# A change to a kernel

A Trainium2 kernel in raw Bass. Each change is traced through the code before it is run; then its result is given, and at the end why.

## The inputs

From the reference program:

~~~python
kernel_name = 'mk_cond_seq_d2_seqx_r4_5a461b'
~~~

The reference program's inputs, by name, type and shape:

~~~text
x: float32 [2, 1024, 256]
itok_B_0_7: int32 [2]
condB_safetyscore: float32 [2]
L0_cond_Wi: float32 [8, 256, 1024]
L0_cond_bi: float32 [8, 1024]
L0_cond_Wo: float32 [8, 1024, 256]
L0_cond_bo: float32 [8, 256]
L0_cond_gamma: float32 [8, 256]
L0_cond_beta: float32 [8, 256]
L1_cond_U: float32 [256, 32]
L1_cond_V: float32 [256, 32]
L1_cond_safety_bias: float32 [256]
L1_cond_gate_w1: float32 [64, 256]
L1_cond_gate_b1: float32 [64]
L1_cond_gate_w2: float32 [1, 64]
L1_cond_gate_b2: float32 [1]
L1_cond_resp_w: float32 [256, 32]
L1_cond_resp_b: float32 [256]
~~~

## The kernel

This version passes the check below. Parts that the changes do not touch are left out, as marked.

~~~python
from contextlib import ExitStack
import concourse.bass as bass
from concourse import mybir
P = 128
F32 = mybir.dt.float32
F32R = mybir.dt.float32r
I32 = mybir.dt.int32
ALU = mybir.AluOpType
ACT = mybir.ActivationFunctionType
AX_X = mybir.AxisListType.X
B, S, H = 2, 1024, 256
E, F = 8, 1024
R = 32
GH = 64
BT = 512
NB = B * S // BT
BPS = NB // B
TB = BT // P
TPS = S // P
NT = B * TPS
KH = H // P
# ... lines 22 to 27 stand in the diff
                    gate_w1, gate_b1, gate_w2, gate_b2, resp_w, resp_b, out):
    x_v = x.rearrange("b (n p) h -> p (b n) h", p=P)
    out_v = out.rearrange("b (n p) h -> p (b n) h", p=P)
    Wi_rows = Wi.rearrange("e h i -> (e h) i")
    Wo_rows = Wo.rearrange("e i h -> (e i) h")
    bi_rows = bi.rearrange("e (a p) -> (e a) p", p=P)
    with ExitStack() as ctx:
        def sb(name, shape, dt=F32):
            return ctx.enter_context(nc.sbuf_tensor(name, shape, dt))
        def bank(name):
            return ctx.enter_context(nc.psum_tensor(name, [P, 512], F32))
        def sem(name):
            return ctx.enter_context(nc.semaphore(name))
        xr = sb("xr", [P, NT, H])
        xT_hi = sb("xT_hi", [P, 2, KH, BT], F32R)
        xT_lo = sb("xT_lo", [P, 2, KH, BT], F32R)
        wi_raw = sb("wi_raw", [P, KH, F])
        wo_raw = sb("wo_raw", [P, NI, H])
        wi_hi = sb("wi_hi", [P, B, KH, F], F32R)
        wi_lo = sb("wi_lo", [P, B, KH, F], F32R)
        wo_hi = sb("wo_hi", [P, B, NI, H], F32R)
        wo_lo = sb("wo_lo", [P, B, NI, H], F32R)
        hf = sb("hf", [P, UPB, BT])
# ... lines 51 to 57 stand in the diff
        biT = sb("biT", [P, B * NI])
        bn6 = sb("bn6", [P, NT, 6])
        mv = sb("mv", [P, NT, 2])
        ve = sb("ve", [P, NT])
        rstd = sb("rstd", [P, NT])
        idx = sb("idx", [1, B], I32)
        ident = sb("ident", [P, P])
# ... lines 65 to 68 left out
        UV = sb("UV", [P, 2, KH, R])
        rw = sb("rw", [P, KH, R])
        UT = sb("UT", [R, H])
        rwT = sb("rwT", [R, H])
        mask = sb("mask", [2 * R, R])
        eye2 = sb("eye2", [2 * R, R])
        gram = sb("gram", [2 * R, R])
        gs = sb("gs", [2 * R, 2 * R])
        gs_row = sb("gs_row", [2 * R, 2, 2 * R])
# ... lines 78 to 83 stand in the diff
        gs_rn = sb("gs_rn", [2 * R, 1])
        Ln = sb("Ln", [2 * R, R])
        LnT = sb("LnT", [2 * R, R])
        gw_sb = sb("gw_sb", [2 * R, R])
        uo_top = sb("uo_top", [R, R])
        urep = sb("urep", [P, KH, 3, R])
        vtv = sb("vtv", [R, 3, R])
        ur = sb("ur", [R, H])
        g_hi = sb("g_hi", [P, H], F32R)
        resp_rhs = sb("resp_rhs", [P, H], F32R)
        bias_raw = sb("bias_raw", [P, H])
# ... lines 95 to 101 stand in the diff
        w2c = sb("w2c", [GH, 1])
        w2rep = sb("w2rep", [GH, P])
        b2c = sb("b2c", [P, 1])
        b2h = sb("b2h", [P, 1])
# ... lines 106 to 108 left out
        h1 = sb("h1", [GH, B])
        act_t = sb("act_t", [P, B])
        act_s = sb("act_s", [P, B])
        strength = sb("strength", [P, B])
        up = [bank(f"up{i}") for i in range(UPB)]
        dn = [bank(f"dn{i}") for i in range(2)]
        tp = [bank(f"tp{i}") for i in range(2)]
        misc = bank("misc")
        idx_in = sem("idx_in")
        x_in = [sem(f"x_in{i}") for i in range(NB)]
# ... lines 119 to 126 left out
        out_done = sem("out_done")
# ... lines 128 to 135 left out
        tx_lo = sem("tx_lo")
        th_done = sem("th_done")
        th_out = sem("th_out")
# ... lines 139 to 149 left out
        gelu_done = sem("gelu_done")
        hlo_done = sem("hlo_done")
        down_done = sem("down_done")
        r_done = sem("r_done")
# ... lines 154 to 160 left out
        hs_done = sem("hs_done")
        key_done = sem("key_done")
        row_done = sem("row_done")
        f_done = sem("f_done")
        gsu_done = sem("gsu_done")
        alg_pe = sem("alg_pe")
        alg_dve = sem("alg_dve")
        rhs_dve = sem("rhs_dve")
        pj_done = sem("pj_done")
        pj_hi = sem("pj_hi")
        pj_lo = sem("pj_lo")
# ... lines 172 to 190 stand in the diff
        def wo_cut(t, b, c):
            return t[:, b, c * KCUT:(c + 1) * KCUT, :]
        @block.sync
        def _(sp):
            sp.dma_start(idx[:], itok.rearrange("(a n) -> a n", a=1)).then_inc(idx_in, 16)
            sp.dma_start(xr[:, 0:TB, :], x_v[:, 0:TB, :]).then_inc(x_in[0], 16)
            sp.dma_start(UV[:, 0, :, :], U.rearrange("(k p) r -> p k r", p=P)).then_inc(uv_in, 16)
            sp.wait_ge(idx_in, 16)
            e = [sp.value_load(idx[0:1, b:b + 1], min_val=0, max_val=E - 1) for b in range(B)]
            def wi_of(b):
                return Wi_rows[bass.ds(e[b] * H, H), :].rearrange("(k p) i -> p k i", p=P)
            def wo_of(b):
                return Wo_rows[bass.ds(e[b] * F, F), :].rearrange("(k p) h -> p k h", p=P)
            def rows_of(b):
                for j, src in enumerate((bo, gamma, beta)):
                    sp.dma_start(rows3[0:1, b, j, :], src[bass.ds(e[b], 1), :]).then_inc(rows_in[b], 16)
            for c in range(WC):
                cut = slice(c * WCUT, (c + 1) * WCUT)
                sp.dma_start(wi_raw[:, :, cut], wi_of(0)[:, :, cut]).then_inc(wi_in[c], 16)
                if c == 0:
                    for b in range(B):
                        sp.dma_start(bi_sb[b * NI:(b + 1) * NI, :],
                                     bi_rows[bass.ds(e[b] * NI, NI), :]).then_inc(bi_in, 16)
            rows_of(0)
            sp.dma_start(wo_raw[:], wo_of(0)).then_inc(wo_in[0], 16)
            sp.dma_start(xr[:, TB:2 * TB, :], x_v[:, TB:2 * TB, :]).then_inc(x_in[1], 16)
            sp.dma_start(w1_sb[:], gate_w1).then_inc(gate_in, 16)
            sp.dma_start(b1c[:], gate_b1.rearrange("(n a) -> n a", a=1)).then_inc(gate_in, 16)
            sp.dma_start(w2c[:], gate_w2.rearrange("a n -> n a")).then_inc(gate_in, 16)
            sp.dma_start(b2c[:], gate_b2.rearrange("(a n) -> a n", a=1).to_broadcast([P, 1])).then_inc(gate_in, 16)
            sp.dma_start(sc_sb[:], score.rearrange("(a n) -> a n", a=1).to_broadcast([P, B])).then_inc(gate_in, 16)
            sp.dma_start(rw[:], resp_w.rearrange("(k p) r -> p k r", p=P)).then_inc(rw_in, 16)
            rows_of(1)
            sp.wait_ge(consts, 3)
            for j, src in enumerate((resp_b, safety_bias, resp_b, safety_bias)):
                sp.dma_start(bias_raw[96 + j:97 + j, :],
                             src.rearrange("(a n) -> a n", a=1)).then_inc(bias_in, 16)
            sp.wait_ge(wi0_hi, WC)
            sp.wait_ge(wi0_lo, WC)
            sp.dma_start(wi_raw[:], wi_of(1)).then_inc(wi_in[WC], 16)
            for i in range(2, NB):
                sp.dma_start(xr[:, i * TB:(i + 1) * TB, :],
                             x_v[:, i * TB:(i + 1) * TB, :]).then_inc(x_in[i], 16)
            sp.wait_ge(wo0_hi, WC)
# ... lines 235 to 249 stand in the diff
            g = nc.gpsimd
            count = {}
            def finish(ins, done=pool_seq):
                count[done.name] = count.get(done.name, 0) + 1
                ins.then_inc(done, 1)
                pool.wait_ge(done, count[done.name])
            finish(g.memset(ident[:], 0.0))
            finish(g.affine_select(out=ident[:], in_=ident[:], compare_op=ALU.not_equal, fill=1.0, base=0,
                                   pattern=[[-1, P]], channel_multiplier=1), consts)
            finish(g.memset(below[:], 1.0))
# ... lines 260 to 265 stand in the diff
            def gs_factor(i):
                pool.wait_ge(row_done, i + 1)
                d = gs_row[:, i % 2, i:i + 1]
                finish(g.tensor_tensor(gs_n[:, i:i + 1], d, half_pos[0:2 * R, :], ALU.pow))
                finish(g.tensor_scalar(gs_ne[:, i:i + 1], gs_n[:, i:i + 1], GS_EPS, None, ALU.add))
                finish(g.tensor_tensor(gs_f[:, i:i + 1], gs_ne[:, i:i + 1], neg_two[0:2 * R, :],
                                       ALU.pow), f_done)
            def wo_lo_part(b, c, hi_done, n, done):
                pool.wait_ge(hi_done, n)
                finish(g.tensor_tensor(wo_cut(wo_lo, b, c), wo_raw[:, c * KCUT:(c + 1) * KCUT, :],
                                       wo_cut(wo_hi, b, c).bitcast(F32), ALU.subtract), done)
            def wi_lo_part(c):
                pool.wait_ge(w1_hi, c + 1)
                finish(g.tensor_tensor(wi_cut(wi_lo, 1, c), wi_raw[:, :, c * WCUT:(c + 1) * WCUT],
                                       wi_cut(wi_hi, 1, c).bitcast(F32), ALU.subtract), wi1_lo_p)
            def spread_rows(b):
                pool.wait_ge(rows_in[b], 48)
                finish(g.partition_broadcast(bc3[:, b, :, :].rearrange("p j h -> p (j h)"),
                                             rows3[0:1, b, :, :].rearrange("p j h -> p (j h)")), bc_done)
            def add_bo(d):
                if d % TB == 0:
                    pool.wait_ge(tx_done, KH * (d // TB + 1))
                finish(g.tensor_tensor(xr[:, d, :], xr[:, d, :], bc3[:, d // TPS, 0, :], ALU.add), xb_done)
# ... lines 289 to 305 stand in the diff
                            wo_lo_part(0, c, wo0_hi, c + 1, wo0_lo_p)
                        elif it == 6:
                            add_bo(1)
                            add_bo(2)
# ... lines 310 to 326 stand in the diff
            nc.scalar.activation(act_t[:, 0:1], ident[:, 0:1], ACT.Gelu)
            act.dma_start(UV[:, 1, :, :], V.rearrange("(k p) r -> p k r", p=P)).then_inc(uv_in, 16)
# ... lines 329 to 339 stand in the diff
                act.wait_ge(up_done, u + 1)
                if u >= UPB:
                    act.wait_ge(hlo_done, u - UPB + 1)
                bias = biT[:, b * NI + it:b * NI + it + 1]
                nc.scalar.activation(hf[:, u % UPB, :], up[u % UPB][:], ACT.Gelu, bias=bias)
                nc.scalar.activation(h_hi[:, it, :], up[u % UPB][:], ACT.Gelu, bias=bias)\
                  .then_inc(gelu_done, 1)
            def w1_part(n):
                m, c = divmod(n, WC)
                if m == 0:
                    act.wait_ge(wi_in[WC], 16)
                    o, raw = wi_cut(wi_hi, 1, c), wi_raw[:, :, c * WCUT:(c + 1) * WCUT]
                else:
# ... lines 353 to 367 stand in the diff
                nc.scalar.activation(wi_cut(wi_hi, 0, c), wi_raw[:, :, c * WCUT:(c + 1) * WCUT],
                                     ACT.Copy).then_inc(wi0_hi, 1)
            tx_evac(0, 0)
# ... lines 371 to 374 left out
            nc.scalar.activation(biT[:], misc[:, 0:B * NI], ACT.Copy).then_inc(setup_act, 1)
            act.wait_ge(setup_act, 1)
            for blk in range(NB):
                for it in range(NI):
# ... lines 379 to 386 stand in the diff
                if blk == 0:
                    act.wait_ge(gate_in, 80)
                    nc.scalar.activation(mod_t[:], sc_sb[:], ACT.Tanh, scale=0.5).then_inc(gate_act, 1)
                    act.wait_ge(setup_pe, 2)
                    nc.scalar.activation(w1T[:].rearrange("p k n -> p (k n)"), misc[:, 0:KH * GH],
                                         ACT.Copy).then_inc(setup_act, 1)
                    act.wait_ge(setup_pe, 3)
                    nc.scalar.activation(UT[:], misc[0:R, 0:H], ACT.Copy)
                    nc.scalar.activation(rwT[:], misc[0:R, H:2 * H], ACT.Copy).then_inc(setup_act, 1)
# ... lines 396 to 410 stand in the diff
            seq = [0]
            def link(ins):
                seq[0] += 1
                ins.then_inc(dve_seq, 1)
                dve.wait_ge(dve_seq, seq[0])
            def tx_rest(blk, k):
                dve.wait_ge(tx_hi, KH * blk + k + 1)
                v.tensor_tensor(xT_lo[:, blk % 2, k, :], tp[k][:],
                                xT_hi[:, blk % 2, k, :].bitcast(F32), ALU.subtract).then_inc(tx_lo, 1)
            def wi_rest(b, c, done):
                v.tensor_tensor(wi_cut(wi_lo, b, c), wi_raw[:, :, c * WCUT:(c + 1) * WCUT],
                                wi_cut(wi_hi, b, c).bitcast(F32), ALU.subtract).then_inc(done, 1)
            def wo_rest(b, c, done):
                v.tensor_tensor(wo_cut(wo_lo, b, c), wo_raw[:, c * KCUT:(c + 1) * KCUT, :],
                                wo_cut(wo_hi, b, c).bitcast(F32), ALU.subtract).then_inc(done, 1)
            def gs_spread(i):
                if i < R:
                    if i > 0:
                        dve.wait_ge(gsu_done, i)
                    v.stream_shuffle(gs_row[:, i % 2, i:], gs[:, i:], [i] * R).then_inc(row_done, 1)
            def gs_keys(i):
                if i + 1 < R:
                    dve.wait_ge(f_done, i + 1)
                    v.scalar_tensor_tensor(out=gs_c[:, i:i + 1], in0=gs[:, i:i + 1],
                                           scalar=gs_f[:, i:i + 1], in1=mask[:, i:i + 1],
                                           op0=ALU.mult, op1=ALU.mult).then_inc(key_done, 1)
            def gs_eliminate(i):
                if i + 1 < R:
                    cols = slice(i + 1, R + i + 1)
                    dve.wait_ge(key_done, i + 1)
                    v.scalar_tensor_tensor(out=gs[:, cols], in0=gs_row[:, i % 2, cols],
                                           scalar=gs_c[:, i:i + 1], in1=gs[:, cols],
                                           op0=ALU.mult, op1=ALU.subtract, reverse1=True)\
                     .then_inc(gsu_done, 1)
            def gs_step(i):
                gs_keys(i)
                gs_eliminate(i)
                gs_spread(i + 1)
            def h_low(u):
                dve.wait_ge(gelu_done, u + 1)
                v.tensor_tensor(h_lo[:, u % NI, :], hf[:, u % UPB, :],
                                h_hi[:, u % NI, :].bitcast(F32), ALU.subtract).then_inc(hlo_done, 1)
            def ln_sum(d):
                dve.wait_ge(xb_done, d + 1)
                dve.wait_ge(down_done, d + 1)
                v.tensor_tensor(xr[:, d, :], dn[d % 2][:, 0:H], xr[:, d, :], ALU.add).then_inc(r_done, 1)
            def ln_partial(d):
                dve.wait_ge(r_done, d + 1)
                v.bn_stats(bn6[:, d, :], xr[:, d, :]).then_inc(bn_done, 1)
# ... lines 460 to 462 left out
            def ln_guard(d):
                dve.wait_ge(mv_done, d + 1)
                v.tensor_scalar(ve[:, d:d + 1], mv[:, d, 1:2], LN_EPS, None, ALU.add).then_inc(stat_done, 1)
            def ln_gamma(d):
                dve.wait_ge(mv_done, d + 1)
                v.scalar_tensor_tensor(out=xr[:, d, :], in0=xr[:, d, :], scalar=mv[:, d, 0:1],
                                       in1=bc3[:, d // TPS, 1, :], op0=ALU.subtract, op1=ALU.mult)\
                 .then_inc(y_done, 1)
            def ln_beta(d):
                dve.wait_ge(y_done, d + 1)
                dve.wait_ge(rstd_done, d + 1)
# ... lines 474 to 493 stand in the diff
                rows = slice(q * R, (q + 1) * R)
                v.tensor_copy(mask[rows, :], below[rows, rows])
                v.tensor_copy(eye2[rows, :], ident[rows, rows])
                v.tensor_copy(gs[rows, R:2 * R], ident[rows, rows])
            link(v.tensor_tensor(row_t[96:P, 0:1], ident[96:P, 96:97], ident[96:P, 97:98], ALU.add))
            link(v.tensor_tensor(row_m[96:P, :], ident[96:P, 98:99], ident[96:P, 99:100], ALU.add))
            link(v.tensor_tensor(row_w[96:P, :], row_t[96:P, 0:1], row_m[96:P, :], ALU.subtract))
            dve.wait_ge(gram_pe, 1)
            v.tensor_copy(gram[:], dn[0][0:2 * R, 0:R])
            link(v.tensor_copy(gs[:, 0:R], dn[0][0:2 * R, 0:R]))
# ... lines 504 to 508 left out
            gs_step(0)
            for blk in range(NB):
                for it in range(NI):
                    u = blk * NI + it
# ... lines 513 to 520 stand in the diff
                        c = it - 2
                        v.tensor_copy(wo_cut(wo_hi, 0, c), wo_raw[:, c * KCUT:(c + 1) * KCUT, :])\
                         .then_inc(wo0_hi, 1)
                    h_low(u)
                    if blk == 0 and it >= NI - WD:
                        c = it - (NI - WD) + WC - WD
                        dve.wait_ge(wo0_hi, c + 1)
                        wo_rest(0, c, wo0_lo_d)
                    if blk >= 1 and it == 0:
                        ln_beta(blk * TB - 1)
                    if blk == 1 and it in (1, 3):
                        c = WC - WD + it // 2
                        dve.wait_ge(w1_hi, c + 1)
                        wi_rest(1, c, wi1_lo_d)
                    if blk == BPS and it in (1, 4):
# ... lines 536 to 552 stand in the diff
                    v.tensor_copy(w2rep[:], w2c[:].to_broadcast([GH, P]))
# ... lines 554 to 592 stand in the diff
                        v.scalar_tensor_tensor(out=resp_rhs[96:P, :], in0=bias_raw[96:P, :],
                                               scalar=row_m[96:P, :], in1=g_hi[96:P, :].bitcast(F32),
# ... lines 595 to 640 stand in the diff
                if u >= UPB:
                    pe.wait_ge(gelu_done, u - UPB + 1)
                cut = slice(it * P, (it + 1) * P)
                parts = [(wi_hi, xT_hi), (wi_lo, xT_hi), (wi_hi, xT_lo)]
                for k in range(KH):
                    for n, (w, xs) in enumerate(parts):
                        if it == 0:
                            pe.wait_ge(tx_lo if xs is xT_lo else tx_hi, KH * blk + k + 1)
                        if blk == 0 and k == 0 and xs is xT_hi:
                            pe.wait_ge(wi0_lo if w is wi_lo else wi0_hi, it * WC // NI + 1)
                        if blk == BPS and it == 0 and k == 0 and n == 0:
                            pe.wait_ge(wi1_lo_p, WC - WD)
                            pe.wait_ge(wi1_lo_d, WD)
                        last = nc.tensor.matmul(up[u % UPB][:], w[:, b, k, cut], xs[:, s, k, :],
                                                start=(k == 0 and n == 0),
                                                stop=(k == KH - 1 and n == len(parts) - 1))
                last.then_inc(up_done, 1)
            def down_tile(d):
                blk, t = divmod(d, TB)
                b = blk // BPS
                if d >= 2:
                    pe.wait_ge(r_done, d - 1)
                cut = slice(t * P, (t + 1) * P)
                new_wo = t == 0 and blk in (0, BPS)
                parts = [(h_hi, wo_hi), (h_lo, wo_hi), (h_hi, wo_lo)] if new_wo else \
                        [(h_hi, wo_hi), (h_hi, wo_lo), (h_lo, wo_hi)]
                if t == 0:
                    order = [(k, part) for part in parts for k in range(NI)]
                else:
                    order = [(k, part) for k in range(NI) for part in parts]
                for n, (k, (h, w)) in enumerate(order):
                    if t == 0:
                        pe.wait_ge(hlo_done if h is h_lo else gelu_done, blk * NI + k + 1)
                    if new_wo:
# ... lines 675 to 678 left out
                        elif w is wo_hi:
                            pe.wait_ge(w1_hi, WC + c + 1)
                        elif blk == 0:
# ... lines 682 to 684 left out
                    last = nc.tensor.matmul(dn[d % 2][:, 0:H], h[:, k, cut], w[:, b, k, :],
                                            start=(n == 0), stop=(n == len(order) - 1))
                    if blk == 3:
# ... lines 688 to 752 stand in the diff
            x_transposes(0, 0)
            pe.wait_ge(uv_in, 32)
            for m in range(2):
                for k in range(KH):
                    last = nc.tensor.matmul(dn[0][m * R:(m + 1) * R, 0:R], UV[:, m, k, :], UV[:, m, k, :],
                                            start=(k == 0), stop=(k == KH - 1))
            last.then_inc(gram_pe, 1)
            x_transposes(0, 1)
            pe.wait_ge(bi_in, 32)
            nc.tensor.transpose(misc[:, 0:B * NI], bi_sb[:], ident[0:B * NI, 0:B * NI])\
              .then_inc(setup_pe, 1)
# ... lines 764 to 771 stand in the diff
                for t in range(TB):
                    if blk == 0 and t == 1:
                        pe.wait_ge(gate_in, 80)
                        pe.wait_ge(setup_act, 1)
                        for k in range(KH):
                            last = nc.tensor.transpose(misc[:, k * GH:(k + 1) * GH],
                                                       w1_sb[:, k * P:(k + 1) * P], ident[0:GH, 0:GH])
                        last.then_inc(setup_pe, 1)
                    if blk == 0 and t == 2:
                        pe.wait_ge(rw_in, 16)
                        pe.wait_ge(setup_act, 2)
                        for k in range(KH):
                            nc.tensor.transpose(misc[0:R, k * P:(k + 1) * P], UV[:, 0, k, :], ident[:])
                        for k in range(KH):
# ... lines 786 to 808 stand in the diff
        "L1_cond_resp_b"]
def kernel(**inputs):
    import numpy as _np
# ... lines 812 to 820 left out
    out = nc.dram_tensor("out_0", (B, S, H), _mybir.dt.float32, kind="ExternalOutput").ap()
# ... lines 822 to 824 left out
~~~

## The check

Each version is built for the chip and then run in the instruction-level simulator with its race detector on. The run must end, and the outputs must be finite and agree with the reference within bounds. A version can fail by a data race, a semaphore race, a deadlock, NaN or inf, wrong values, a read of memory that it has not written, or a refusal by the build. The simulator fills memory that was never written with NaN and refuses most reads of bytes that still belong to an earlier tile. The race detector takes semaphore waits and drains, with what follows from them, as order. Queue order serves between TensorE's matmuls and transposes, except in the row-tile case below; on another engine it does not order a compute instruction's write after an earlier compute instruction's read, whatever the distance. It also counts as data races, when nothing orders them, two engines on one PSUM bank and 32-partition quadrant, reads included; two matmuls from different row tiles of one tiling mode into one bank and quadrant; and two Pool instructions in which different Q7 cores both read or both write the same 16 partitions, the cores being counted from each operand's start partition. A wait on an engine's compute instruction covers its earlier compute instructions. Most reads of SBUF or PSUM bytes last written under another tensor's name are refused, padding included.

## Change 1, to the kernel above

~~~diff
--- before.py
+++ after.py
@@ -22,6 +22,9 @@
 NI = F // P
 WC = 4
 UPB = 3
+GROUPS = tuple((b * TB, TB) for b in range(NB - 1)) + ((NT - 4, 2), (NT - 2, 2))
+PROJ_ORDER = (0, 1, 3, 2, 4)
+RESP_ORDER = (0, 2, 4, 6, NT - 4, NT - 8, NT - 6, NT - 2)
 LN_EPS = 1e-12
 GS_EPS = 1e-8
 def cond_seq_kernel(nc, x, itok, score, Wi, bi, Wo, bo, gamma, beta, U, V, safety_bias,
@@ -51,7 +54,7 @@
         h_hi = sb("h_hi", [P, NI, BT], F32R)
         h_lo = sb("h_lo", [P, NI, BT], F32R)
         hsT = sb("hsT", [P, NB, KH, BT])
-        hs_sum = sb("hs_sum", [P, NB, KH])
+        hs_sum = sb("hs_sum", [P, len(GROUPS), KH])
         rows3 = sb("rows3", [1, B, 3, H])
         bc3 = sb("bc3", [P, B, 3, H])
         bi_sb = sb("bi_sb", [B * NI, P])
@@ -78,6 +81,8 @@
         gs_n = sb("gs_n", [2 * R, R])
         gs_ne = sb("gs_ne", [2 * R, R])
         gs_f = sb("gs_f", [2 * R, R])
+        ones = sb("ones", [P, 1])
+        scaled = sb("scaled", [P, 2, H])
         gs_c = sb("gs_c", [2 * R, R])
         gs_d = sb("gs_d", [2 * R, R])
         gs_dn = sb("gs_dn", [2 * R, 1])
@@ -95,7 +100,7 @@
         row_w = sb("row_w", [P, 1])
         row_m = sb("row_m", [P, 1])
         row_t = sb("row_t", [P, 2])
-        proj = sb("proj", [P, NB, BT], F32R)
+        proj = sb("proj", [P, NT * P], F32R)
         w1_sb = sb("w1_sb", [GH, H])
         w1T = sb("w1T", [P, KH, GH])
         b1c = sb("b1c", [GH, 1])
@@ -172,19 +177,25 @@
         z_done = sem("z_done")
         g_act = sem("g_act")
         str_done = sem("str_done")
+        sum_pe = sem("sum_pe")
+        sum_dve = sem("sum_dve")
         fin_pe = sem("fin_pe")
         fin_dve = sem("fin_dve")
+        fin_act = sem("fin_act")
+        fin_pool = sem("fin_pool")
         dve_seq = sem("dve_seq")
         pool_seq = sem("pool_seq")
         block = ctx.enter_context(nc.Block())
         WCUT = F // WC
         KCUT = NI // WC
         WD = 2
-        resp_banks = [up[2], dn[0], dn[1]]
+        resp_banks = [up[2], misc, up[2], misc, up[2], misc, dn[0], dn[1]]
+        POOL_PAIR = len(RESP_ORDER) - 2
+        gate_banks = [misc, tp[1]]
         WARM = 10
-        GS_UNITS = ((0, 2, 4, 6), (0, 2, 3, 5, 6), (0, 2, 3, 5, 6), (0, 2, 3, 5, 6))
-        gs_places = [(0, -1)] + [(blk, place) for blk in range(NB)
-                                 for place in GS_UNITS[blk] + tuple(range(NI, NI + TB))]
+        GS_BLOCK = tuple(("up", it) for it in range(0, NI, 2)) + (("turn", 0),) \
+            + tuple(("down", t) for t in range(TB))
+        gs_places = [(0, "start", 0)] + [(blk,) + place for blk in range(NB) for place in GS_BLOCK]
         gs_at = {place: i for i, place in enumerate(gs_places) if i < R}
         def wi_cut(t, b, c):
             return t[:, b, :, c * WCUT:(c + 1) * WCUT]
@@ -235,15 +246,15 @@
             sp.wait_ge(wo0_lo_d, WD)
             sp.wait_ge(wo0_lo_p, WC - WD)
             sp.dma_start(wo_raw[:], wo_of(1)).then_inc(wo_in[1], 16)
-            n = 0
-            for d in range(0, TPS, 2):
-                sp.wait_ge(fin_dve, d + 2)
+            for j, d in enumerate(RESP_ORDER):
+                if j == POOL_PAIR:
+                    continue
+                sp.wait_ge(fin_dve, j + 1 - (j > POOL_PAIR))
                 sp.dma_start(out_v[:, d:d + 2, :], xr[:, d:d + 2, :]).then_inc(out_done, 16)
-                n += 16
-            for d in range(TPS, NT):
-                sp.wait_ge(fin_dve, d + 1)
-                sp.dma_start(out_v[:, d, :], xr[:, d, :]).then_inc(out_done, 16)
-                n += 16
+            d = RESP_ORDER[POOL_PAIR]
+            sp.wait_ge(fin_pool, 1)
+            sp.dma_start(out_v[:, d:d + 2, :], xr[:, d:d + 2, :]).then_inc(out_done, 16)
+            n = 16 * len(RESP_ORDER)
             sp.wait_ge(out_done, n)
         @block.gpsimd
         def _(pool):
@@ -260,6 +271,7 @@
             finish(g.affine_select(out=below[:], in_=below[:], compare_op=ALU.is_gt, fill=0.0, base=0,
                                    pattern=[[-1, P]], channel_multiplier=1), consts)
             finish(g.memset(half_pos[:], 0.5))
+            finish(g.memset(ones[:], 1.0))
             finish(g.memset(half_neg[:], -0.5))
             finish(g.memset(neg_two[:], -2.0))
             finish(g.memset(bias_raw[:], 0.0), consts)
@@ -289,17 +301,17 @@
             def inv_std(d):
                 pool.wait_ge(stat_done, d + 1)
                 finish(g.tensor_tensor(rstd[:, d:d + 1], ve[:, d:d + 1], half_neg[:], ALU.pow), rstd_done)
-            def gs_next(blk, place):
-                i = gs_at.get((blk, place), R)
+            def gs_next(blk, phase, n):
+                i = gs_at.get((blk, phase, n), R)
                 if i + 1 < R:
                     gs_factor(i + 1)
             gs_factor(0)
-            gs_next(0, -1)
+            gs_next(0, "start", 0)
             spread_rows(0)
             add_bo(0)
             for blk in range(NB):
                 for it in range(NI):
-                    gs_next(blk, it)
+                    gs_next(blk, "up", it)
                     if blk == 0:
                         if it in (3, 5):
                             c = (it - 3) // 2
@@ -310,17 +322,21 @@
                         elif it == 7:
                             add_bo(3)
                     elif it % 2 == 1:
-                        if blk == BPS and it == 1:
-                            spread_rows(1)
                         add_bo(blk * TB + it // 2)
+                gs_next(blk, "turn", 0)
                 for t in range(TB):
-                    gs_next(blk, NI + t)
+                    gs_next(blk, "down", t)
                     inv_std(blk * TB + t)
                     if blk == 0 and t >= TB - (WC - WD):
                         wi_lo_part(t - (TB - (WC - WD)))
                     if blk == BPS - 1 and t >= TB - (WC - WD):
                         c = t - (TB - (WC - WD))
                         wo_lo_part(1, c, w1_hi, WC + c + 1, wo1_lo_p)
+                    if blk == BPS - 1 and t == 0:
+                        spread_rows(1)
+            d = RESP_ORDER[POOL_PAIR]
+            pool.wait_ge(fin_act, 1)
+            finish(g.tensor_tensor(xr[:, d:d + 2, :], scaled[:], xr[:, d:d + 2, :], ALU.add), fin_pool)
         @block.scalar
         def _(act):
             act.wait_ge(consts, 1)
@@ -329,11 +345,19 @@
             def tx_evac(blk, k):
                 act.wait_ge(tx_done, KH * blk + k + 1)
                 nc.scalar.activation(xT_hi[:, blk % 2, k, :], tp[k][:], ACT.Copy).then_inc(tx_hi, 1)
-            def th_evac(blk):
+            def th_evac(g):
+                d, n = GROUPS[g]
+                blk, t = divmod(d, TB)
+                o = hsT[:, blk, :, t * P:(t + n) * P]
+                if g == len(GROUPS) - 1:
+                    act.wait_ge(th_done, KH * g + 1)
+                    nc.scalar.activation(o, tp[0][:, 0:KH * n * P].rearrange("p (k t) -> p k t", k=KH),
+                                         ACT.Copy).then_inc(th_out, 1)
+                    return
                 for k in range(KH):
-                    act.wait_ge(th_done, KH * blk + k + 1)
-                    nc.scalar.activation(hsT[:, blk, k, :], tp[k][:], ACT.Copy,
-                                         accum_out=hs_sum[:, blk, k:k + 1]).then_inc(th_out, 1)
+                    act.wait_ge(th_done, KH * g + k + 1)
+                    nc.scalar.activation(o[:, k, :], tp[k][:, 0:n * P], ACT.Copy,
+                                         accum_out=hs_sum[:, g, k:k + 1]).then_inc(th_out, 1)
             def gelu(u):
                 blk, it = divmod(u, NI)
                 b = blk // BPS
@@ -353,15 +377,18 @@
                     act.wait_ge(wo_in[1], 16)
                     o, raw = wo_cut(wo_hi, 1, c), wo_raw[:, c * KCUT:(c + 1) * KCUT, :]
                 nc.scalar.activation(o, raw, ACT.Copy).then_inc(w1_hi, 1)
-            def proj_hi(blk):
-                act.wait_ge(pj_done, blk + 1)
-                nc.scalar.activation(proj[0:96, blk, :], up[blk % 2][0:96, :], ACT.Copy).then_inc(pj_hi, 1)
+            def proj_hi(j):
+                d, n = GROUPS[PROJ_ORDER[j]]
+                act.wait_ge(pj_done, j + 1)
+                nc.scalar.activation(proj[0:96, d * P:(d + n) * P], up[j % 2][0:96, 0:n * P],
+                                     ACT.Copy).then_inc(pj_hi, 1)
             def gate(b):
+                z = gate_banks[b]
                 act.wait_ge(z_done, 2 * b + 1)
-                nc.scalar.activation(h1[:, b:b + 1], misc[0:GH, 0:1], ACT.Relu, bias=b1c[:],
+                nc.scalar.activation(h1[:, b:b + 1], z[0:GH, 4:5], ACT.Relu, bias=b1c[:],
                                      scale=1.0 / S).then_inc(g_act, 1)
                 act.wait_ge(z_done, 2 * b + 2)
-                nc.scalar.activation(act_t[:, b:b + 1], misc[:, 4:5], ACT.Tanh, bias=b2h[:],
+                nc.scalar.activation(act_t[:, b:b + 1], z[:, 8:9], ACT.Tanh, bias=b2h[:],
                                      scale=0.5).then_inc(g_act, 1)
             def w0_part(c):
                 act.wait_ge(wi_in[c], 16)
@@ -379,8 +406,6 @@
                     gelu(blk * NI + it)
                     if blk == 0 and it + 2 < WC:
                         w0_part(it + 2)
-                    if blk >= 1 and it == 5:
-                        th_evac(blk - 1)
                 if blk + 1 < NB:
                     for k in range(KH):
                         tx_evac(blk + 1, k)
@@ -396,15 +421,23 @@
                 if blk < BPS:
                     for c in range(WC):
                         w1_part(blk * WC + c)
+                if blk >= 1:
+                    th_evac(blk - 1)
                 if blk == 2:
                     act.wait_ge(gate_dve, 1)
                     gate(0)
-                if blk == 3:
-                    for i in range(3):
-                        proj_hi(i)
+            proj_hi(0)
+            proj_hi(1)
             th_evac(3)
+            proj_hi(2)
+            proj_hi(3)
+            th_evac(4)
             gate(1)
-            proj_hi(3)
+            proj_hi(4)
+            act.wait_ge(fin_pe, POOL_PAIR + 1)
+            act.wait_ge(str_done, 2)
+            nc.scalar.activation(scaled[:].rearrange("p t h -> p (t h)"), resp_banks[POOL_PAIR][:],
+                                 ACT.Copy, scale=strength[:, 1:2]).then_inc(fin_act, 1)
         @block.vector
         def _(dve):
             v = nc.vector
@@ -474,20 +507,24 @@
                 v.scalar_tensor_tensor(out=xr[:, d, :], in0=xr[:, d, :], scalar=rstd[:, d:d + 1],
                                        in1=bc3[:, d // TPS, 2, :], op0=ALU.mult, op1=ALU.add)\
                  .then_inc(hs_done, 1)
-            def proj_rest(blk):
-                dve.wait_ge(pj_hi, blk + 1)
-                v.tensor_tensor(proj[64:96, blk, :], up[blk % 2][64:96, :],
-                                proj[64:96, blk, :].bitcast(F32), ALU.subtract).then_inc(pj_lo, 1)
+            def proj_rest(j):
+                d, n = GROUPS[PROJ_ORDER[j]]
+                o = proj[64:96, d * P:(d + n) * P]
+                dve.wait_ge(pj_hi, j + 1)
+                v.tensor_tensor(o, up[j % 2][64:96, 0:n * P], o.bitcast(F32), ALU.subtract)\
+                 .then_inc(pj_lo, 1)
             def gate_strength(b):
                 dve.wait_ge(g_act, 2 * b + 2)
                 link(v.tensor_scalar(act_s[:, b:b + 1], act_t[:, b:b + 1], 0.5, 0.5, ALU.mult, ALU.add))
                 v.tensor_tensor(strength[:, b:b + 1], act_s[:, b:b + 1], mod_s[:, b:b + 1], ALU.mult)\
                  .then_inc(str_done, 1)
                 dve.wait_ge(str_done, b + 1)
-            def final(d):
-                dve.wait_ge(fin_pe, d + 1)
-                v.scalar_tensor_tensor(out=xr[:, d, :], in0=resp_banks[d % 3][:, 0:H],
-                                       scalar=strength[:, d // TPS:d // TPS + 1], in1=xr[:, d, :],
+            def final(j):
+                d = RESP_ORDER[j]
+                dve.wait_ge(fin_pe, j + 1)
+                tiles = xr[:, d:d + 2, :].rearrange("p t h -> p (t h)")
+                v.scalar_tensor_tensor(out=tiles, in0=resp_banks[j][:],
+                                       scalar=strength[:, d // TPS:d // TPS + 1], in1=tiles,
                                        op0=ALU.mult, op1=ALU.add).then_inc(fin_dve, 1)
             dve.wait_ge(consts, 2)
             for q in range(2):
@@ -513,8 +550,8 @@
                     if blk == 0 and it + 1 < WC:
                         dve.wait_ge(wi0_hi, it + 2)
                         wi_rest(0, it + 1, wi0_lo)
-                    if (blk, it) in gs_at:
-                        gs_step(gs_at[blk, it])
+                    if (blk, "up", it) in gs_at:
+                        gs_step(gs_at[blk, "up", it])
                     if blk == 0 and 2 <= it < 2 + WC:
                         if it == 2:
                             dve.wait_ge(wo_in[0], 16)
@@ -536,17 +573,19 @@
                         c = WC - WD + it // 4
                         dve.wait_ge(w1_hi, WC + c + 1)
                         wo_rest(1, c, wo1_lo_d)
-                if blk == 3:
-                    dve.wait_ge(f_done, R)
-                    dve.wait_ge(gsu_done, R - 1)
-                    link(v.tensor_tensor(gs_d[:], gs_ne[:], eye2[:], ALU.mult))
-                    link(v.reduce_sum(gs_dn[:], gs_d[:], axis=AX_X))
-                    link(v.reciprocal(gs_rn[:], gs_dn[:]))
-                    link(v.tensor_scalar(Ln[:], gs[:, R:2 * R], gs_rn[:], None, ALU.mult))
-                    v.transpose(LnT[:], Ln[:]).then_inc(alg_dve, 1)
+                    if blk == NB - 1 and it == NI - 2:
+                        dve.wait_ge(f_done, R)
+                        dve.wait_ge(gsu_done, R - 1)
+                        link(v.tensor_tensor(gs_d[:], gs_ne[:], eye2[:], ALU.mult))
+                        link(v.reduce_sum(gs_dn[:], gs_d[:], axis=AX_X))
+                        link(v.reciprocal(gs_rn[:], gs_dn[:]))
+                        link(v.tensor_scalar(Ln[:], gs[:, R:2 * R], gs_rn[:], None, ALU.mult))
+                        v.transpose(LnT[:], Ln[:]).then_inc(alg_dve, 1)
                 if blk + 1 < NB:
                     for k in range(KH):
                         tx_rest(blk + 1, k)
+                if (blk, "turn", 0) in gs_at:
+                    gs_step(gs_at[blk, "turn", 0])
                 if blk == 0:
                     dve.wait_ge(gate_act, 1)
                     v.tensor_scalar(b2h[:], b2c[:], 0.5, None, ALU.mult)
@@ -554,39 +593,44 @@
                     v.tensor_scalar(mod_s[:], mod_t[:], 0.5, 0.5, ALU.mult, ALU.add).then_inc(gate_dve, 1)
                 for t in range(TB):
                     d = blk * TB + t
-                    step = gs_at.get((blk, NI + t), R)
+                    step = gs_at.get((blk, "down", t), R)
                     if blk == 3 and t == 0:
                         dve.wait_ge(alg_pe, 1)
-                        v.tensor_copy(gw_sb[R:2 * R, :], tp[0][R:2 * R, 0:R])
+                        v.tensor_copy(gw_sb[R:2 * R, :], up[2][R:2 * R, 0:R])
                         v.tensor_copy(uo_top[:], misc[0:R, 0:R]).then_inc(alg_dve, 1)
                         uo = misc[:, 0:KH * R].rearrange("p (k r) -> p k r", k=KH)
                         for k in range(KH):
                             last = v.tensor_copy(urep[:, k, :, :],
                                                  uo[:, k, :].unsqueeze(1).to_broadcast([P, 3, R]))
                         last.then_inc(alg_dve, 1)
+                        dve.wait_ge(alg_pe, 2)
+                        v.tensor_copy(vtv[:], up[2][0:R, 0:R].unsqueeze(1).to_broadcast([R, 3, R]))
+                        v.tensor_copy(ur[:], misc[0:R, 0:H]).then_inc(alg_dve, 1)
                     if blk == 3 and t == 1:
-                        dve.wait_ge(alg_pe, 2)
-                        v.tensor_copy(vtv[:], tp[0][0:R, 0:R].unsqueeze(1).to_broadcast([R, 3, R]))
-                        v.tensor_copy(ur[:], misc[0:R, 0:H]).then_inc(alg_dve, 1)
-                    if blk == 3 and t == 2:
                         dve.wait_ge(alg_pe, 3)
                         link(v.tensor_copy(g_hi[0:96, :], misc[0:96, 0:H]))
                         v.tensor_copy(resp_rhs[0:R, :], g_hi[0:R, :].bitcast(F32))
                         v.tensor_copy(resp_rhs[2 * R:3 * R, :], g_hi[2 * R:3 * R, :].bitcast(F32))
                         v.tensor_tensor(resp_rhs[R:2 * R, :], misc[R:2 * R, 0:H],
                                         g_hi[R:2 * R, :].bitcast(F32), ALU.subtract).then_inc(rhs_dve, 1)
+                    if blk == 3 and t >= 2:
+                        proj_rest(t - 2)
+                        final(2 * t - 4)
+                        final(2 * t - 3)
                     if blk == 3 and t == 3:
-                        proj_rest(0)
+                        proj_rest(2)
                     ln_sum(d)
                     gs_keys(step)
                     ln_partial(d)
                     gs_eliminate(step)
                     ln_moments(d)
                     gs_spread(step + 1)
-                    if t >= 1:
+                    if blk < 3 and t >= 1:
                         ln_beta(d - 1)
                     ln_guard(d)
                     ln_gamma(d)
+                    if blk == 3:
+                        ln_beta(d)
                     if blk == 1 and t == 0:
                         dve.wait_ge(bias_in, 64)
                         link(v.tensor_copy(g_hi[96:P, :], bias_raw[96:P, :]))
@@ -595,46 +639,43 @@
                                                op0=ALU.mult, op1=ALU.subtract, reverse1=True)
                     if blk == 1 and t >= 1:
                         for i in ((0,), (1,), (2, 3))[t - 1]:
-                            v.tensor_copy(proj[96:P, i, :], row_w[96:P, :].to_broadcast([R, BT]))
+                            v.tensor_copy(proj[96:P, i * BT:(i + 1) * BT], row_w[96:P, :].to_broadcast([R, BT]))
                 if blk == 2:
                     gate_strength(0)
-            ln_beta(NT - 1)
-            for d in range(4):
-                final(d)
-                if d == 0:
-                    proj_rest(1)
-            proj_rest(2)
+            dve.wait_ge(sum_pe, 1)
+            v.tensor_copy(hs_sum[:, len(GROUPS) - 1, :], tp[1][:, 0:KH]).then_inc(sum_dve, 1)
+            proj_rest(3)
+            gate_strength(1)
             final(4)
             final(5)
-            gate_strength(1)
-            for d in range(6, 10):
-                final(d)
-            proj_rest(3)
-            for d in range(10, NT):
-                final(d)
+            proj_rest(4)
+            final(7)
         @block.tensor
         def _(pe):
             def x_transposes(blk, k):
                 pe.wait_ge(x_in[blk], 16)
-                if blk == 1:
-                    pe.wait_ge(tx_lo, k + 1)
-                elif blk >= 2:
-                    pe.wait_ge(th_out, KH * (blk - 2) + k + 1)
+                if blk in (1, 2):
+                    pe.wait_ge(tx_lo, KH * (blk - 1) + k + 1)
+                elif blk >= 3:
+                    pe.wait_ge(th_out, KH * (blk - 3) + k + 1)
                 for t in range(TB):
                     last = nc.tensor.transpose(tp[k][:, t * P:(t + 1) * P],
                                                xr[:, blk * TB + t, k * P:(k + 1) * P], ident[:])
                 last.then_inc(tx_done, 1)
-            def hs_transposes(blk):
-                pe.wait_ge(hs_done, (blk + 1) * TB)
+            def hs_transposes(g):
+                d, n = GROUPS[g]
+                pe.wait_ge(hs_done, d + n)
                 for k in range(KH):
-                    if blk + 1 < NB:
-                        pe.wait_ge(tx_lo, KH * (blk + 1) + k + 1)
+                    if g + 2 < NB:
+                        pe.wait_ge(tx_lo, KH * (g + 2) + k + 1)
                     else:
-                        pe.wait_ge(alg_dve, 4)
-                    for t in range(TB):
-                        last = nc.tensor.transpose(tp[k][:, t * P:(t + 1) * P],
-                                                   xr[:, blk * TB + t, k * P:(k + 1) * P], ident[:])
-                    last.then_inc(th_done, 1)
+                        pe.wait_ge(th_out, KH * (g - 1) + k + 1)
+                    for t in range(n):
+                        o = tp[0][:, (k * n + t) * P:(k * n + t + 1) * P] if g == len(GROUPS) - 1 else \
+                            tp[k][:, t * P:(t + 1) * P]
+                        last = nc.tensor.transpose(o, xr[:, d + t, k * P:(k + 1) * P], ident[:])
+                    if g < len(GROUPS) - 1 or k == KH - 1:
+                        last.then_inc(th_done, 1)
             def up_unit(u):
                 blk, it = divmod(u, NI)
                 b, s = blk // BPS, blk % 2
@@ -688,65 +729,91 @@
                         beside(t, n)
                 last.then_inc(down_done, 1)
             def beside(t, n):
-                if (t, n) == (0, 15):
+                if (t, n) == (0, 8):
                     pe.wait_ge(alg_dve, 1)
                     pe.wait_ge(setup_act, 3)
-                    pe.wait_ge(th_out, KH * 3)
-                    nc.tensor.matmul(tp[0][R:2 * R, 0:R], gram[R:2 * R, :], LnT[R:2 * R, :],
+                    pe.wait_ge(gelu_done, NB * NI)
+                    nc.tensor.matmul(up[2][R:2 * R, 0:R], gram[R:2 * R, :], LnT[R:2 * R, :],
                                      start=True, stop=True)
                     for j in range(KH):
                         small = nc.tensor.matmul(misc[:, j * R:(j + 1) * R], UT[:, j * P:(j + 1) * P],
                                                  LnT[0:R, :], start=True, stop=True)
                     small.then_inc(alg_pe, 1)
-                if (t, n) == (1, 12):
+                if (t, n) == (0, 20):
                     pe.wait_ge(alg_dve, 3)
-                    nc.tensor.matmul(tp[0][0:R, 0:R], LnT[R:2 * R, :], gw_sb[R:2 * R, :],
+                    nc.tensor.matmul(up[2][0:R, 0:R], LnT[R:2 * R, :], gw_sb[R:2 * R, :],
                                      start=True, stop=True)
                     nc.tensor.matmul(misc[0:R, 0:H], uo_top[:], rwT[:], start=True, stop=True)\
                       .then_inc(alg_pe, 1)
-                if (t, n) == (1, 22):
-                    project(0)
-                if (t, n) == (2, 6):
+                if (t, n) == (1, 8):
                     pe.wait_ge(alg_dve, 4)
                     nc.tensor.matmul(misc[0:96, 0:H], vtv[:].rearrange("p j r -> p (j r)"), ur[:],
                                      start=True, stop=True).then_inc(alg_pe, 1)
-                if (t, n) == (3, 2):
+                if (t, n) == (1, 12):
+                    project(0)
+                if (t, n) == (2, 12):
+                    response(0)
+                    response(1)
                     project(1)
-            def project(blk):
-                if blk >= 2:
-                    pe.wait_ge(pj_lo, blk - 1)
+                if (t, n) == (3, 0):
+                    hs_transposes(3)
+                if (t, n) == (3, 12):
+                    response(2)
+                    response(3)
+                    project(2)
+            def project(j):
+                g = PROJ_ORDER[j]
+                d, n = GROUPS[g]
+                blk, t = divmod(d, TB)
+                if j >= 2:
+                    pe.wait_ge(pj_lo, j - 1)
                 pe.wait_ge(gelu_done, NB * NI)
-                pe.wait_ge(th_out, KH * (blk + 1))
+                pe.wait_ge(th_out, KH * (g + 1) if g < len(GROUPS) - 1 else KH * g + 1)
                 for k in range(KH):
-                    last = nc.tensor.matmul(up[blk % 2][0:96, :],
+                    last = nc.tensor.matmul(up[j % 2][0:96, 0:n * P],
                                             urep[:, k, :, :].rearrange("p j r -> p (j r)"),
-                                            hsT[:, blk, k, :], start=(k == 0), stop=(k == KH - 1))
+                                            hsT[:, blk, k, t * P:(t + n) * P],
+                                            start=(k == 0), stop=(k == KH - 1))
                 last.then_inc(pj_done, 1)
+            def last_sums():
+                d, n = GROUPS[-1]
+                pe.wait_ge(hs_done, NT)
+                pe.wait_ge(th_out, KH * (len(GROUPS) - 1))
+                for k in range(KH):
+                    for t in range(n):
+                        last = nc.tensor.matmul(tp[1][:, k:k + 1], xr[:, d + t, k * P:(k + 1) * P],
+                                                ones[:], start=(t == 0), stop=(t == n - 1))
+                last.then_inc(sum_pe, 1)
             def gate_hidden(b):
-                pe.wait_ge(th_out, KH * (b * BPS + BPS))
-                n = 0
-                for s in range(BPS):
-                    for k in range(KH):
-                        last = nc.tensor.matmul(misc[0:GH, 0:1], w1T[:, k, :],
-                                                hs_sum[:, b * BPS + s, k:k + 1], start=(n == 0),
-                                                stop=(n == BPS * KH - 1))
-                        n += 1
+                groups = (range(BPS), range(BPS, len(GROUPS)))[b]
+                if b == 0:
+                    pe.wait_ge(th_out, KH * BPS)
+                else:
+                    pe.wait_ge(sum_dve, 1)
+                terms = [(g, k) for g in groups for k in range(KH)]
+                for n, (g, k) in enumerate(terms):
+                    last = nc.tensor.matmul(gate_banks[b][0:GH, 4:5], w1T[:, k, :], hs_sum[:, g, k:k + 1],
+                                            start=(n == 0), stop=(n == len(terms) - 1))
                 last.then_inc(z_done, 1)
             def gate_out(b):
                 pe.wait_ge(g_act, 2 * b + 1)
-                nc.tensor.matmul(misc[:, 4:5], w2rep[:], h1[:, b:b + 1], start=True, stop=True)\
+                nc.tensor.matmul(gate_banks[b][:, 8:9], w2rep[:], h1[:, b:b + 1], start=True, stop=True)\
                   .then_inc(z_done, 1)
-            def response(d):
-                blk, t = divmod(d, TB)
-                pe.wait_ge(pj_lo, blk + 1)
-                if d == 0:
+            def response(j):
+                d = RESP_ORDER[j]
+                group = [g for g, (first, n) in enumerate(GROUPS) if first <= d < first + n][0]
+                pe.wait_ge(pj_lo, PROJ_ORDER.index(group) + 1)
+                if j == 0:
                     pe.wait_ge(rhs_dve, 1)
-                if d in (1, 2):
-                    pe.wait_ge(r_done, NT - 2 + d)
-                if d >= 3:
-                    pe.wait_ge(fin_dve, d - 2)
-                nc.tensor.matmul(resp_banks[d % 3][:, 0:H], proj[:, blk, t * P:(t + 1) * P],
-                                 resp_rhs[:], start=True, stop=True).then_inc(fin_pe, 1)
+                if 2 <= j < 6:
+                    pe.wait_ge(fin_dve, j - 1)
+                if j >= 6:
+                    pe.wait_ge(r_done, NT - 7 + j)
+                for t in range(2):
+                    last = nc.tensor.matmul(resp_banks[j][:, t * H:(t + 1) * H],
+                                            proj[:, (d + t) * P:(d + t + 1) * P],
+                                            resp_rhs[:], start=True, stop=True)
+                last.then_inc(fin_pe, 1)
             pe.wait_ge(consts, 1)
             for n in range(WARM):
                 nc.tensor.matmul(up[0][:, 0:P], ident[:], ident[:], start=True, stop=True)
@@ -764,8 +831,6 @@
             for blk in range(NB):
                 for it in range(NI):
                     up_unit(blk * NI + it)
-                    if blk >= 1 and it == 4:
-                        hs_transposes(blk - 1)
                 if blk + 1 < NB:
                     for k in range(KH):
                         x_transposes(blk + 1, k)
@@ -786,23 +851,23 @@
                             last = nc.tensor.transpose(misc[0:R, H + k * P:H + (k + 1) * P],
                                                        rw[:, k, :], ident[:])
                         last.then_inc(setup_pe, 1)
-                    if blk == 2 and t == 1:
+                    if blk >= 1 and t == 1:
+                        hs_transposes(blk - 1)
+                    if blk == 2 and t == 2:
                         pe.wait_ge(gate_dve, 1)
                         gate_hidden(0)
-                    if blk == 2 and t == 2:
+                    if blk == 2 and t == 3:
                         gate_out(0)
                     down_tile(blk * TB + t)
-            project(2)
-            for d in range(3):
-                response(d)
-            hs_transposes(3)
-            for d in range(3, 6):
-                response(d)
+            project(3)
+            response(4)
+            last_sums()
+            hs_transposes(4)
             gate_hidden(1)
             gate_out(1)
-            project(3)
-            for d in range(6, NT):
-                response(d)
+            project(4)
+            for j in range(5, len(RESP_ORDER)):
+                response(j)
 _INS = ["x", "itok_B_0_7", "condB_safetyscore", "L0_cond_Wi", "L0_cond_bi", "L0_cond_Wo", "L0_cond_bo",
         "L0_cond_gamma", "L0_cond_beta", "L1_cond_U", "L1_cond_V", "L1_cond_safety_bias",
         "L1_cond_gate_w1", "L1_cond_gate_b1", "L1_cond_gate_w2", "L1_cond_gate_b2", "L1_cond_resp_w",
~~~

### Trace

1. The hunks, in order.
- Constants: GROUPS = (0,4),(4,4),(8,4),(12,2),(14,2); PROJ_ORDER; RESP_ORDER = 0,2,4,6,12,8,10,14.
- `hs_sum` has five groups; new `ones`, `scaled`; `proj` is flat, 2048 columns.
- Semaphores `sum_pe`, `sum_dve`, `fin_act`, `fin_pool`; response banks up2, misc, up2, misc, up2, misc, dn0, dn1; gate banks misc, tp1; new GS_BLOCK.
- SP: eight paired output DMAs.
- Pool: `ones` memset, turn step, earlier `spread_rows(1)`, final add of pair 10.
- ACT: grouped `th_evac`, moved; reordered `proj_hi`; `scaled`.
- DVE: grouped `proj_rest`, paired `final`, algebra at (3, it 6), moved waits, sums copy.
- PE: moved transposes, algebra into up2, `last_sums`, paired responses.

2. Does elimination finish before the algebra? One start place plus nine per block: block 3 begins at index 28, so up 0, 2, 4, 6 are 28 to 31. At up 4 `gs_step(30)` brings `gsu_done` to 31 and spreads row 31. Pool at the same place runs `gs_factor(31)`, which waits `row_done` 32 and makes `f_done` 32. At it 6 the waits `f_done, R` and `gsu_done, R - 1` are therefore met. `gs_step(31)` does nothing. A middle trip: step i at DVE needs `f_done` i+1, given by Pool at place i-1, including the new turn place. No cycle.

3. Could moving `spread_rows(1)` stall Pool or come late? It waits `rows_in[1]` 48, from DMAs issued before SP's `consts` wait. It runs in block 1, t 0, and `finish` waits it before `add_bo(8)`. DVE's first read of `bc3[:, 1]` follows `xb_done` 9.

4. The tp banks. `x_transposes(2, k)` waits `tx_lo` 3+k, so block 1 is read out. `hs_transposes(0)` in block 1, t 1 waits `hs_done` 4 (`ln_beta(3)` at block 1, it 0) and `tx_lo` 5+k. `x_transposes(3)` waits `th_out` 1+k. g=1 waits `tx_lo` 7+k; g=2 waits `th_out` 3+k; g=3 waits 5+k; g=4 waits 7 and 8. Each covers the previous reader of that bank.

5. Counts at the end: groups 0 to 3 give `th_done` 8; g=4 increments only at k=1, giving 9. `th_evac(4)` waits `KH * g + 1` = 9 and makes `th_out` 9, which `project(4)` awaits. Four 128-column transposes fill tp0 exactly, and the k,t view matches `hsT[:, 3, :, 256:512]`.

6. Gate sums. `last_sums` multiplies `xr[:, d+t, k*P:(k+1)*P]` transposed by `ones`: per-feature token sums, the layout `hs_sum` needs. It waits `hs_done` 16 and `th_out` 8, so tp1 is free. Is `ones` known written to PE? Its Pool memset precedes `rstd_done` increments, which DVE awaits before `hs_done`. The DVE copy increments `sum_dve`, awaited before `gate_hidden(1)` writes tp1 column 4. `gate_out` writes column 8 only after `g_act` 3. Groups 2, 3, 4 cover all 1024 tokens. For batch 0, `th_out` 4 covers groups 0 and 1. The second column's start in tp1 clears bits after the first column is complete, and PSUM data stays, by the Trainium skill's PSUM page.

7. Algebra in up2 and misc. At (0,8) PE waits `gelu_done` 32, which frees up2 and covers ACT's `gate(0)` read of misc; the gate precedes block 3's gelus. At (0,20) `alg_dve` 3 covers DVE's reads of both banks; at (1,8) `alg_dve` 4 covers the next. DVE waits `alg_pe` 1 and 2 in t 0, before `ln_sum(12)`. Both increments come inside `down_tile(12)`, which of `r_done` needs only 11. `response(0)` needs `rhs_dve`, after DVE's last misc read. Do the row tiles conflict? The two small up2 matmuls both use rows 32 to 63, in different output quadrants; the misc ones use row 0.

8. Projections: j 0..4 use up0, up1, up0, up1, up0. `project(2)` waits `pj_lo` 1, (3) waits 2, (4) waits 3. `proj_rest` follows `pj_hi`, so both readers of the bank are done. `th_out` waits are 2, 4, 8, 6, 9, each enough for its group. ACT runs `proj_hi(1)` before `th_evac(3)`. `project(1)` is at (2,12) and `hs_transposes(3)` at (3,0), the same order.

9. Does the interleaving deadlock? DVE at t 2 waits `pj_hi` 1, met by `project(0)` at (1,12), then finals 0 and 1. PE issues those responses at (2,12), needing only `pj_lo` 1 and `rhs_dve`. At t 3 DVE does `proj_rest(1)`, finals 2 and 3, `proj_rest(2)`, all before `ln_sum(15)`. PE at (3,0) needs `hs_done` 14, given at t 1 by the immediate `ln_beta(13)`; `down_tile(15)` itself needs `r_done` 14. At (3,12), `pj_lo` 2 and `fin_dve` 1 and 2 suffice for the two responses. The `ln_beta` count is still 16: 3, 7 and 11 at it 0, then 12 to 15 in place.

10. The tail. PE: `project(3)`, `response(4)` (`pj_lo` 3, `fin_dve` 3), sums, transposes, gate, `project(4)`, responses 5 to 7. DVE: sums copy, `proj_rest(3)`, strength, finals 4 and 5, `proj_rest(4)`, final 7. `response(7)` needs `pj_lo` 5, after final 5, which needs only `fin_pe` 6. ACT: `proj_hi(2)`, `(3)`, `th_evac(4)`, `gate(1)`, `proj_hi(4)`. It matches PE's production.

11. Response banks. `response(2)` to `response(5)` wait `fin_dve` 1 to 4, the final that read the same bank two earlier. j=6 waits `r_done` 15, covering `ln_sum(14)` on dn0; j=7 waits 16 for dn1. ACT's read of dn0 and DVE's of dn1 are separate banks. The operand `proj[:, (d + t) * P...]` matches the flat columns that `proj_hi` writes. Rows 96 up were filled in block 1, before `rhs_dve`.

12. In-place finals. Is a write of `xr` ordered after PE's transpose reads? `fin_pe` is signalled after them in PE order: 12 and 13 are transposed at (3,0), before `response(4)`, and 14 and 15 before `response(7)`. Pool's pair 10: `fin_act` follows `fin_pe` 7, which carries PE's transposes and DVE's `ln_beta`. `scaled` is written whole, [P, 512], from a bank that two matmuls filled; `str_done` 2 covers its pointer scale. The Trainium skill's ScalarE page gives scale as immediate or [128,1] pointer. Pool's operands are all SBUF, shapes [P, 2, H].

13. SP: j 0..5 wait `fin_dve` 1..6; j=7 waits 8-1 = 7, matching seven DVE finals. Pair 10 waits `fin_pool` 1. Eight DMAs make 128 = n, and only the full total is awaited.

14. Space: `scaled` adds 2 KiB. The large buffers come to 186 KiB and the rest, with `scaled`, to about 18 KiB, under the skill's roughly 208. PSUM still has eight banks.

15. No fault is found. The riskiest access is Pool's in-place add to `xr[:, 10:12, :]` with ACT's read of dn0 behind it. It is closed by `pe.wait_ge(r_done, NT - 7 + j)`, `act.wait_ge(fin_pe, POOL_PAIR + 1)` and `pool.wait_ge(fin_act, 1)`. Next is tp1, shared by sums and gate, closed by `pe.wait_ge(sum_dve, 1)`. The forecast is a pass; the remaining doubt is a small slip in the dense handoffs.

Verdict before the run: it passes the check (chance of passing: 87 in 100).

### Result

The version passed the check.

## Why change 1 passed

A near version deadlocked:

~~~text
DeadlockException: Deadlock detected!
simulate(): machine quiescent with 31 timeline(s) still parked — deadlock:
  core 0 I-161: parked on SemWait { wait: SyncWait { sync_type: semaphore, id: 170, ant_name: Some("fin_dve"), wait_mode: sem_ge_imm, wait_value: Some(1), wait_reg: None }, receive_overhead_ns: 0 }
  core 0 I-1699: parked on SemWait { wait: SyncWait { sync_type: semaphore, id: 130, ant_name: Some("th_out"), wait_mode: sem_ge_imm, wait_value: Some(1), wait_reg: None }, receive_overhead_ns: 29 }
[cut]
~~~

From that version to this one:

~~~diff
--- before.py
+++ after.py
@@ -655,8 +655,8 @@
             def x_transposes(blk, k):
                 pe.wait_ge(x_in[blk], 16)
-                if blk == 1:
-                    pe.wait_ge(tx_lo, k + 1)
-                elif blk >= 2:
-                    pe.wait_ge(th_out, KH * (blk - 2) + k + 1)
+                if blk in (1, 2):
+                    pe.wait_ge(tx_lo, KH * (blk - 1) + k + 1)
+                elif blk >= 3:
+                    pe.wait_ge(th_out, KH * (blk - 3) + k + 1)
                 for t in range(TB):
                     last = nc.tensor.transpose(tp[k][:, t * P:(t + 1) * P],
~~~

The likeliest place to break was the order on the `tp` banks. This change moves `hs_transposes(blk - 1)` from up unit 4 to down tile 1, so block 1 now issues `x_transposes(2, k)` before `hs_transposes(0)`.

The near version kept the old wait, `th_out` 1 + k for block 2. `th_out` first rises in `th_evac(0)`, which needs `th_done` from `hs_transposes(0)`, and that stands behind the wait on PE's own queue. The message fits: I-1699 is parked on `th_out` 1, likely the wait of `x_transposes(2, 0)`. The output DMA wait on `fin_dve` 1 follows from it. Before the change the old place issued `hs_transposes(0)` first.

Here `pe.wait_ge(tx_lo, KH * (blk - 1) + k + 1)` asks for 3 + k. `tx_rest(1, k)` supplies it in DVE's block 0, after the up units and before the down tiles, behind its own wait on `tx_hi`, so both readers of `tp[k]` are done. For block 3, `th_out` 1 + k is met by `th_evac(0)`, whose transposes were issued in block 1, and it names the last reader.

The deciding rule comes from the code: a wait must not need an increment that depends on later work in the same queue.

The trace in hindsight. The forecast was right. Step 4 decided it: "`x_transposes(2, k)` waits `tx_lo` 3+k, so block 1 is read out" recounts correctly, as do the `th_out` and `tx_lo` values of groups 0 to 4. It closed the overwrite but never asked whether each wait could be met in the new issue order. Step 9 asked about deadlock only for the end of block 3, so this risk was closed only in part, and step 15 ranked other accesses first.

Step 14's "about 18 KiB" rests partly on left-out allocations; the build settles that doubt. The pass also settles the "small slip in the dense handoffs" for the simulator; a chip run is not run.

To carry over. When a block of transposes moves later on the TensorE queue, recheck each wait on a semaphore that its consumers raise: the wait must cover the bank's last reader in the new order, and its increment must not depend on work queued behind it.
